# A change to a kernel

A Trainium2 kernel in raw Bass. Each change is traced through the code before it is run; then its result is given, and at the end why.

## The inputs

From the reference program:

~~~python
kernel_name = 'mk_hybrid_d1_jaxref_r4_5c9068'
~~~

The reference program's inputs, by name, type and shape:

~~~text
L0_attn_a_x: float32 [4, 1024, 256]
L0_attn_a_ln_gamma: float32 [256]
L0_attn_a_ln_beta: float32 [256]
L0_attn_a_w_qkv: float32 [256, 768]
L0_attn_a_b_qkv: float32 [768]
L0_attn_a_w_out: float32 [256, 256]
L0_attn_a_b_out: float32 [256]
L0_attn_b_Wk: float32 [64, 256]
L0_attn_b_Wv: float32 [64, 256]
L0_attn_b_Wq: float32 [64, 256]
L0_attn_b_Wo: float32 [256, 64]
L0_attn_b_ckw: float32 [64, 4]
L0_attn_b_ckb: float32 [64]
L0_attn_b_cvw: float32 [64, 4]
L0_attn_b_cvb: float32 [64]
L0_attn_b_cqw: float32 [64, 4]
L0_attn_b_cqb: float32 [64]
L0_attn_b_mW1: float32 [64, 64]
L0_attn_b_mW2: float32 [64, 64]
L0_attn_b_aW: float32 [64, 256]
L0_attn_b_ab: float32 [64]
L0_attn_b_eW: float32 [64, 256]
L0_attn_b_eb: float32 [64]
L0_attn_b_tW: float32 [64, 256]
L0_attn_b_tb: float32 [64]
L0_attn_b_norm_g: float32 [256]
L0_attn_b_gW: float32 [256, 256]
L0_attn_b_gb: float32 [256]
L0_ffn_weight: float32 [256, 256]
~~~

## The kernel

This version passes the check below. Parts that the changes do not touch are left out, as marked.

~~~python
from collections import namedtuple
from contextlib import ExitStack
import numpy as np
import concourse.bass as bass
from concourse import mybir
ALU = mybir.AluOpType
ACT = mybir.ActivationFunctionType
AX = mybir.AxisListType
F32 = mybir.dt.float32
F32R = mybir.dt.float32r
P = 128
B, T, C = 4, 1024, 256
TOK = B * T
H, HD = 16, 16
CH = C // P
CHUNK = 512
NCH = TOK // CHUNK
TPC = CHUNK // P
NT = TOK // P
# ... lines 20 to 23 left out
        self.eng, self.sem, self.base, self.k = eng, sem, 0, 0
# ... lines 25 to 34 left out
NCOLS = 20
# ... lines 36 to 39 left out
def moments(dve, steps, src, stats, mv, ready, passed):
# ... lines 41 to 45 left out
    for i in range(n):
        ins = dve.bn_aggr(mv[:, i, :], stats[:, i, :])
    ins.then_inc(ready, 1)
def normalise(dve, src, mv, rstd, dst, ready):
    n = src.shape[1]
    for i in range(n):
        ins = dve.tensor_scalar(dst[:, i, :], src[:, i, :], mv[:, i, 0:1], rstd[:, i:i + 1], ALU.subtract, ALU.mult)
    ins.then_inc(ready, 1)
# ... lines 54 to 60 left out
def inverse_deviation(pool, steps, var, const, tmp, rstd, ready):
    steps.did(pool.tensor_tensor(tmp, var, scalar(const, S_LN_EPS, tmp.shape), ALU.add))
    steps.settle()
    pool.tensor_tensor(rstd, tmp, scalar(const, S_MINUS_HALF, rstd.shape), ALU.pow).then_inc(ready, 1)
# ... lines 65 to 73 left out
HP = GH // 2
# ... lines 75 to 87 left out
def load_stacks(sp, qk_parts, stacks, g, slot):
    for qk, stack, part in ((0, stacks["q"], Q_PART), (1, stacks["k"], K_PART)):
        src = qk_parts[qk, bass.ds(g * CG, CG)].rearrange("(hp par d) a t -> par d a hp t", par=2, d=HD)
        for par, base in enumerate(BASES):
            for i in range(PAIRS):
                sp.dma_start(stack[slot][base + i * HD:base + (i + 1) * HD], src[par][:, part[i]]).then_inc(stacks["loaded"][slot], 16)
def project(nc, cols, rows, const, w, qk_parts, stacks, v_all, x_all, heads):
    with ExitStack() as ctx:
# ... lines 96 to 99 left out
        def sem(name):
            sems.append(nc.alloc_semaphore("p1_" + name))
            return sems[-1]
# ... lines 103 to 107 left out
        stats, mv = sb("stats", [P, NCH, TPC, 6]), sb("mv", [P, NCH, TPC, 2])
        ln_mul, ln_add = sb("ln_mul", [P, 2]), sb("ln_add", [P, 2])
        tmp, rstd = sb("var_eps", [P, NCH, 2, TPC]), sb("rstd", [P, NCH, 2, TPC])
        shift, gain = sb("shift", [P, NCH, TPC]), sb("gain", [P, NCH, TPC])
# ... lines 112 to 114 left out
        ps_t = ctx.enter_context(nc.psum_tensor("ps_t", [P, CH, CHUNK], F32))
# ... lines 116 to 124 left out
        own, passed, var_ready, rstd_ready, sums_ready = map(sem, ("vector_steps", "passed", "variance", "rstd", "gain_and_shift"))
# ... lines 126 to 128 left out
        x_c = w["x"].rearrange("(n i p) c -> n p i c", i=TPC, p=P)
# ... lines 130 to 132 left out
        def _(sp):
            for n in range(NCH):
                sp.dma_start(x_all[:, tiles(n)], x_c[n]).then_inc(x_in[n], 16)
# ... lines 136 to 161 left out
        def _(pool):
            made = Steps(pool, consts)
            steps = Steps(pool, pool_own)
            ident, i2 = const["ident"], const["ident2"]
            for tile, value in ((ident[:], 0.0), (ones[:], 1.0), (ln_mul[:, 0:1], 1.0), (ln_mul[:, 1:2], 1.0 + LN_EPS),
# ... lines 167 to 171 left out
            made.did(pool.affine_select(out=ident[:], in_=ident[:], compare_op=ALU.not_equal, fill=1.0, base=0,
                                        pattern=[[-1, P]], channel_multiplier=1))
            made.did(pool.memset(const["zeros"][:], 0.0))
            def deviation(n):
                pool.wait_ge(var_ready, n + 1)
                v = mv[:, n, :, 1].unsqueeze(1).to_broadcast([P, 2, TPC])
# ... lines 178 to 182 left out
                pool.tensor_tensor(rstd[:, n], tmp[:, n], scalar(const, S_MINUS_HALF, [P, 2, TPC]), ALU.pow).then_inc(rstd_ready, 1)
                pool.wait_ge(rstd_ready, n + 1)
                pool.tensor_tensor(gain[:, n], rstd[:, n, 0], scalar(const, S_ONE, [P, TPC]), ALU.add).then_inc(sums_ready, 1)
                steps.did(pool.tensor_tensor(tmp[:, n, 0], mv[:, n, :, 0], rstd[:, n, 0], ALU.mult))
                steps.settle()
                pool.tensor_tensor(shift[:, n], scalar(const, S_ZERO, [P, TPC]), tmp[:, n, 0], ALU.subtract).then_inc(sums_ready, 1)
# ... lines 189 to 200 left out
            for lo in (0, HALF):
                part = slice(lo, lo + HALF)
                made.did(pool.affine_select(out=i2[part], in_=i2[part], compare_op=ALU.not_equal, fill=1.0, base=0,
# ... lines 204 to 216 left out
        def _(dve):
            steps, ternary = Steps(dve, own), Steps(dve, ternary_steps)
            def norm(n):
                dve.wait_ge(x_in[n], 16)
                moments(dve, steps, x_all[:, tiles(n)], stats[:, n], mv[:, n], var_ready, passed)
            def put_h(n):
# ... lines 223 to 225 left out
                normalise(dve, x_all[:, tiles(n)], mv[:, n], rstd[:, n, 1], h[n % 2], h_ready)
            def lower_weights():
                dve.wait_ge(vec_in, 16)
                dve.wait_ge(consts, 11)
                for c in range(CH):
                    dve.tensor_scalar(beta[:, c], ones[:], cols[:, COL_BETA + c:COL_BETA + c + 1], None, ALU.mult).then_inc(beta_ready, 1)
                for c in range(CH):
                    dve.wait_ge(whi_ready, c + 1)
                    dve.scalar_tensor_tensor(out=r32(wq_lo[:, c]), in0=wq[:, c], scalar=cols[:, COL_GAMMA + c:COL_GAMMA + c + 1],
# ... lines 235 to 241 left out
            def column_bias():
                dve.wait_ge(col_bias, 1)
                dve.tensor_tensor(cols[:, COL_BQK:COL_BQK + 4], cols[:, COL_BQK:COL_BQK + 4], ps_v[:, 0, 1, 0:4], ALU.add).then_inc(col_biased, 1)
# ... lines 245 to 249 left out
            def left(n, j):
                dve.wait_ge(hi_ready, 4 * n + j + 1)
                dve.scalar_tensor_tensor(out=r32(parts[:, n % 2, j, 1]), in0=ps_qk[:, j], scalar=cols[:, COL_BQK + j:COL_BQK + j + 1],
# ... lines 253 to 301 left out
        def _(act):
            act.dma_start(cols[:], w["cols"]).then_inc(vec_in, 16)
# ... lines 304 to 312 left out
            def plus_y(n):
                act.wait_ge(sums_ready, 2 * n + 2)
                act.wait_ge(h_ready, n + 1)
                for i in range(TPC):
                    at = x_all[:, TPC * n + i]
                    ins = act.activation(at, at, ACT.Identity, bias=shift[:, n, i:i + 1], scale=gain[:, n, i:i + 1])
                ins.then_inc(x_taken, 1)
            def splits(n):
                for j in range(4):
# ... lines 322 to 324 left out
                    act.activation(r32(parts[:, n % 2, j, 0]), ps_qk[:, j], ACT.Identity,
                                   bias=cols[:, COL_BQK + j:COL_BQK + j + 1]).then_inc(hi_ready, 1)
# ... lines 327 to 330 left out
            for c in range(CH):
                act.activation(r32(wq_hi[:, c]), wq[:, c], ACT.Identity, scale=cols[:, COL_GAMMA + c:COL_GAMMA + c + 1]).then_inc(whi_ready, 1)
# ... lines 333 to 342 left out
        def _(pe):
            def transposes(n):
# ... lines 345 to 347 left out
                for c in range(CH):
                    for i in range(TPC):
                        ins = pe.transpose(ps_t[:, c, i * P:(i + 1) * P], h[n % 2][:, i, c * P:(c + 1) * P], const["ident"][:])
# ... lines 351 to 420 left out
def attend(nc, rows, const, x_all, qk_parts, stacks, v_all, oT, inverse, heads):
    with ExitStack() as ctx:
        def sb(name, shape, dt=F32):
            return ctx.enter_context(nc.sbuf_tensor(name, shape, dt))
        def sem(name):
            return ctx.enter_context(nc.semaphore("p2_" + name))
# ... lines 427 to 436 left out
        ps_o = ctx.enter_context(nc.psum_tensor("ps_o", [P, CHUNK], F32))
# ... lines 438 to 441 left out
        neg_rows = nc.dram_tensor("neg_rows", (QC, 32, P), F32).ap()
# ... lines 443 to 452 left out
        def _(sp):
            def place_max(g, slot, qc):
# ... lines 455 to 458 left out
                rows_of = neg_rows[qc].rearrange("(a hp par t) q -> par a hp (t q)", a=2, hp=HP, par=2)
                for par, base in enumerate(BASES):
                    sp.dma_start(q_st[slot][base + MROW:base + ROWS, :, qc * CHUNK:(qc + 1) * CHUNK], rows_of[par]).then_inc(m_in[qc], 16)
# ... lines 462 to 581 left out
        def _(pe):
# ... lines 583 to 615 left out
            def weigh_last(g, u, qc, kt, half, first):
                if kt:
                    weigh(g, u, qc, kt - 1, half)
                elif qc:
                    weigh(g, u, 0, KT - 1, half)
                elif not first:
# ... lines 622 to 654 left out
HALF = 64
LO, HI = slice(0, HALF), slice(HALF, P)
MC = 128
NM = T // MC
SMALL_C, SMALL_E, SMALL_AB, SMALL_F, SMALL_THETA, SMALL_K2 = range(6)
HALO = 3
Mix = namedtuple("Mix", ("on_sync on_gpsimd on_scalar on_vector on_tensor keys_stored scans_stored terms_stored last_terms memory_terms scan_steps mean_ready aqb_ready kq_ready pre sig_ea sig_t vT kce zT hT G aqb kv_c q_c zT_lo eta keep ab C_ z hid ps_p ps_t ps_a states_zeroed th_ready f_ready gates_ready gate_ready th_taken hT_ready gate_taken g_ready kv_taken"))
Remember = namedtuple("Remember", "on_sync on_gpsimd on_scalar on_vector on_tensor")
def mix(ctx, nc, const, cols, oT, inverse, heads, x_all, gate_all, mem, states):
    def sb(name, shape, dt=F32):
        return ctx.enter_context(nc.sbuf_tensor("p3_" + name, shape, dt))
    def sem(name):
        return ctx.enter_context(nc.semaphore("p3_" + name))
# ... lines 668 to 671 left out
    hT, zT, zT_lo = two("hT", [P, CH, CHUNK]), two("zT", [P, CH, CHUNK]), sb("zT_lo", [P, CH, CHUNK])
    z, hid = sb("z", [P, TPC, C]), sb("hid", [P, TPC, C])
    stats, mv = sb("stats", [P, 2, 2, TPC, 6]), sb("mv", [P, 2, 2, TPC, 2])
    rstd, tmp = sb("rstd", [P, 2, 2, TPC]), sb("tmp", [P, 2, 2, TPC])
# ... lines 676 to 687 left out
    ps_a = ctx.enter_context(nc.psum_tensor("p3_a", [P, 2, 2, C], F32))
    ps_t = ctx.enter_context(nc.psum_tensor("p3_t", [P, CH, CHUNK], F32))
    ps_p = ctx.enter_context(nc.psum_tensor("p3_p", [P, 4, CHUNK], F32))
# ... lines 691 to 702 left out
    states_zeroed, zTlo_ready, last_taken = sem("states_zeroed"), sem("zT_lo"), sem("last_columns")
# ... lines 704 to 742 left out
        for it in ITERATIONS:
# ... lines 744 to 797 left out
    def on_gpsimd(pool):
# ... lines 799 to 808 left out
        for before, _, _, part in convolutions:
            pool.memset(before[0][part, 0:HALO], 0.0).then_inc(zeros_set, 1)
        def deviation(n, k, var_ready, ready):
            pool.wait_ge(var_ready, n + 1)
            inverse_deviation(pool, steps, mv[:, n % 2, k, :, 1], const, tmp[:, n % 2, k], rstd[:, n % 2, k], ready)
# ... lines 814 to 817 left out
        for it in ITERATIONS:
# ... lines 819 to 830 left out
    def on_scalar(act, first_sigmoids, first_a_squares, first_e_squares):
        def project_copies(n):
            s = n % 2
            theta_b = cols[HI, COL_THETA_B:COL_THETA_B + 1]
# ... lines 835 to 847 left out
            act.activation(sig_ea[:], ps_p[:, 2], ACT.Sigmoid, bias=cols[:, COL_GATE_B:COL_GATE_B + 1]).then_inc(p_taken, 1)
            act.wait_ge(sig_ready, 2 * n + 1)
            act.activation(sig_t[HI], sig_t[HI], ACT.Sigmoid).then_inc(sig_ready, 1)
        def oldest_taps(n):
            s = n % 2
            act.wait_ge(p_taken, 3 * n + 2)
            if s:
                for before, _, _, part in convolutions:
                    act.activation(before[1][part, 0:HALO], before[0][part, CHUNK:], ACT.Copy).then_inc(halo_set, 1)
# ... lines 857 to 861 left out
            for before, after, col, part in convolutions:
                act.activation(after[s][part], before[s][part, 0:CHUNK], ACT.Identity, bias=cols[part, col + 4:col + 5],
                               scale=cols[part, col:col + 1]).then_inc(pre_ready, 1)
# ... lines 865 to 911 left out
        for it in ITERATIONS:
# ... lines 913 to 953 left out
    def on_vector(dve, first_a, first_errors, first_gradients):
        steps_z, steps_h, steps_c, steps_s = Steps(dve, own_z), Steps(dve, own_h), Steps(dve, own_c), Steps(dve, own_s)
        def add_out(n):
# ... lines 957 to 960 left out
            moments(dve, steps_z, x_of(n), stats[:, n % 2, 0], mv[:, n % 2, 0], var_z, passed)
        def put_z(n):
# ... lines 963 to 965 left out
            normalise(dve, x_of(n), mv[:, n % 2, 0], rstd[:, n % 2, 0], z, z_ready)
        def add_ffn(n):
            dve.wait_ge(z_ready, n + 1)
            for k in range(2):
                dve.wait_ge(f_ready, 2 * n + k + 1)
                dve.tensor_tensor(x_of(n, 2 * k, 2 * k + 2), x_of(n, 2 * k, 2 * k + 2), ps_a[:, k], ALU.add).then_inc(x2_ready, 1)
            dve.wait_ge(x2_ready, 2 * n + 2)
            moments(dve, steps_h, x_of(n), stats[:, n % 2, 1], mv[:, n % 2, 1], var_h, passed)
        def put_h(n):
# ... lines 975 to 977 left out
            normalise(dve, x_of(n), mv[:, n % 2, 1], rstd[:, n % 2, 1], hid, h_ready)
        def tap(n, j):
# ... lines 980 to 984 left out
            for before, after, col, part in convolutions:
                ins = dve.scalar_tensor_tensor(out=after[s][part], in0=before[s][part, j:j + CHUNK], scalar=cols[part, col + j:col + j + 1],
                                               in1=after[s][part], op0=ALU.mult, op1=ALU.add)
# ... lines 988 to 999 left out
        def lower_zT(n):
# ... lines 1001 to 1003 left out
            dve.scalar_tensor_tensor(out=r32(zT_lo[:]), in0=ps_t[:], scalar=const["ternary_scale"][:], in1=zT[n % 2][:],
                                     op0=ALU.mult, op1=ALU.subtract).then_inc(zTlo_ready, 1)
        dve.wait_ge(zeros_set, ZEROS)
        for it in ITERATIONS:
# ... lines 1008 to 1019 left out
            if valid(it + 2):
                add_ffn(it + 2)
# ... lines 1022 to 1039 left out
    def on_tensor(pe, first_keys, first_errors, first_backward):
        ident = const["ident"]
# ... lines 1042 to 1046 left out
        def turn(src, done):
            for c in range(CH):
                for i in range(TPC):
                    ins = pe.transpose(ps_t[:, c, i * P:(i + 1) * P], src[:, i, c * P:(c + 1) * P], ident[:])
            ins.then_inc(done, 1)
        def out_products(n):
            pe.wait_ge(heads["divided"], n + 1)
            for k in range(2):
                if valid(n - 3):
                    pe.wait_ge(gate_taken, 2 * (n - 3) + k + 1)
                elif valid(n - 2):
                    pe.wait_ge(x2_ready, 2 * (n - 2) + k + 1)
                elif n:
                    pe.wait_ge(x1_ready, 2 * (n - 1) + k + 1)
                token_products(k, o[n % 2], w_out, w_ready)
        def ternary_products(k, n):
            for i in range(2 * k, 2 * k + 2):
                for j, rows_j in enumerate((zT[n % 2], zT_lo)):
# ... lines 1065 to 1068 left out
        def ffn_products(n):
            pe.wait_ge(zTlo_ready, n + 1)
# ... lines 1071 to 1082 left out
        def turn_z(n):
# ... lines 1084 to 1086 left out
            elif n:
                pe.wait_ge(zTlo_ready, n)
            turn(z, zT_turned)
        def turn_h(n):
            pe.wait_ge(h_ready, n + 1)
            if valid(n + 1):
                pe.wait_ge(zTlo_ready, n + 2)
# ... lines 1094 to 1108 left out
        def gate_means(n):
            pe.wait_ge(p_taken, 3 * n + 3)
            for j, part in enumerate((LO, HI)):
                pe.matmul(ps_p[:, j], const["mean"][part], sig_ea[part], start=True, stop=True).then_inc(mean_ready, 1)
        def key_products(n):
# ... lines 1114 to 1117 left out
            for i in range(TPC):
                ins = pe.transpose(ps_p[:, 3, i * P:(i + 1) * P], kv_c[s][:, i * P:(i + 1) * P], ident[:])
# ... lines 1120 to 1133 left out
        for it in ITERATIONS:
# ... lines 1135 to 1157 left out
                turn_h(it + 2)
            if valid(it + 4):
                out_products(it + 4)
    return Mix(on_sync, on_gpsimd, on_scalar, on_vector, on_tensor, keys_stored, scans_stored, terms_stored, last_terms, memory_terms, own_s, mean_ready, aqb_ready, kq_ready, pre, sig_ea, sig_t, vT, kce, zT, hT, G, aqb, kv_c, q_c, zT_lo, eta, keep, ab, C_, z, hid, ps_p, ps_t, ps_a, states_zeroed, th_ready, f_ready, gates_ready, gate_ready, th_taken, hT_ready, gate_taken, g_ready, kv_taken)
def remember(ctx, nc, const, rows, w, mem, x_all, gate_all, out, heads, start, m):
    def sb(name, shape, dt=F32):
        return ctx.enter_context(nc.sbuf_tensor("p4_" + name, shape, dt))
    def sem(name):
        return ctx.enter_context(nc.semaphore("p4_" + name))
    def two(name, shape):
        return [sb(f"{name}{s}", shape) for s in range(2)]
    def flat(tile, rows, width, at=0):
        shape = tile.shape
        ap = tile[:]
        if len(shape) == 3:
            ap = ap.rearrange("p a b -> p (a b)")
        ap = ap[:, at:at + rows * width]
        return ap.rearrange("p (a b) -> p a b", a=rows)
    def halves(tile, rows, width):
        return [flat(tile, rows, width, at) for at in (0, rows * width)]
    def blocks(ap, j):
        return ap.rearrange("p b (j n) -> p b j n", j=j)
    w_o, w_t = const["w_o"], const["ternary"]
    kF, aF, ws1, ws2 = start["kF"], start["aF"], [start["ws1"], flat(m.pre[0][0], B, P)], [start["ws2"], flat(m.pre[1][0], B, P)]
    eF, w2, rF = start["eF"], start["w2"], start["rF"]
    vF = [flat(m.sig_ea, B, MC), flat(m.sig_t, B, MC)]
    vT, kce, small = [m.vT[0], flat(m.pre[1][1], B, HALF)], [m.kce[0], flat(m.pre[0][1], B, P)], two("small", [P, B, 6])
    aqb, G, C_, ab = (halves(tile, B, MC) for tile in (m.zT[0], m.zT[1], m.hT[0], m.hT[1]))
    g1, g2 = ([blocks(ap, 2) for ap in halves(tile, B, P)] for tile in heads["o"])
    ace, mixer = (blocks(ap, 2) for ap in halves(heads["inverse"][0], B, P))
    sgF = flat(heads["inverse"][1], B, MC)
    sgT, aT = flat(heads["inverse"][1], B, HALF, B * MC), flat(heads["inverse"][1], B, HALF, B * MC + B * HALF)
    (ds, u), (eT, dz) = halves(m.G[0], B, HALF), halves(m.aqb[0], B, HALF)
    sq, sq_act = flat(m.kv_c[0], B, HALF), m.q_c[0].rearrange("p (j b n) -> p j b n", j=2, b=B)
    sg2, h, hab, G2 = (flat(tile, B, MC) for tile in (m.eta[0], m.keep[0], m.ab[0], m.C_[0]))
    z, junk = m.z, m.hid
    zT, zT_lo = sb("zT", [P, CH, B * P]), m.zT_lo
    norms, factor = sb("norms", [P, 6, B]), sb("factor", [P, B])
    ms, ms_last = sb("ms", [P, 3, B]), sb("ms_last", [P, 3, B])
    moments_of = [(sb("stats" + k, [P, B, 6]), sb("mv" + k, [P, B, 2]), sb("rstd" + k, [P, B]), sb("tmp" + k, [P, B])) for k in ("", "_last")]
    stats, mv, rstd, tmp = moments_of[0]
    shift = sb("shift", [P, B])
    bank = [m.ps_p[:, 0], m.ps_p[:, 1], m.ps_t[:, 0], m.ps_t[:, 1]]
    ps_o, ps_g = m.ps_a, m.ps_p[:, 2:4]
    NEAR = slice(0, B * HALF)
    def cols(b, n):
        return slice(b * n, (b + 1) * n)
    def split(ap):
        return ap.rearrange("p (b n) -> p b n", b=B)
    w_in, set0 = start["weights_loaded"], m.states_zeroed
    keys_in, chain_in, out_in = ([sem(f"{k}{s}") for s in range(2)] for k in ("keys_values", "chain_terms", "output_terms"))
    z_ready, sg_ready, aF_ready, aT_ready = map(sem, ("z1_in_psum", "sigmoids_and_w2", "aF", "aT"))
    p_ready, e_ready, da_ready, slope_ready, lhs_ready = map(sem, ("predictions_in_psum", "eF_and_eT", "da_in_psum", "slope", "mixer_and_ace"))
    squares_a, squares_e, norm_ready, pow_ready, g_ready, st_ready, ws_ready = map(sem, (
        "a_norms", "e_norms", "gradient_norms", "inverse_norms", "gradients", "states_in_psum", "states"))
    z2_ready, sg2_ready, h_ready, ah_ready, G2_ready, hab_ready, r_ready, rF_ready = map(sem, (
        "z2_in_psum", "sigmoid_2", "h", "ah_in_psum", "G2", "h_scaled", "r_in_psum", "rF"))
    o_ready, ms_ready, rms_ready, gated, y_ready = map(sem, ("out_in_psum", "mean_squares", "inverse_rms", "gated", "y"))
    var_ready, rstd_ready, zn_ready, zT_turned, zT_ready, f_ready, x4_ready, x4_out = map(sem, (
        "variance", "rstd", "z", "zT_in_psum", "zT", "ffn_in_psum", "x4", "x4_stored"))
    zTlo_ready, shift_ready = sem("zT_lo"), sem("shift")
    da_taken, passed, gate_ready = sem("da_taken"), sem("passed"), sem("gate_biased")
    NORM_STEPS, WEIGHTS = B + 2, 16 * 2
    own_n, own_s, own_p, own_v, own_a = map(sem, ("norm_steps", "stats_steps", "mean_square_steps", "variance_steps", "slope_steps"))
    out_c = out.rearrange("(b c p) n -> c p b n", b=B, p=P)
    x_c, gate_c = ([a[:].rearrange("p (b c) n -> p c b n", b=B)[:, c] for c in range(NM)] for a in (x_all, gate_all))
    def valid(c):
        return 0 <= c < NM
    LAST = NM - 1
    HB = B // 2
    STEPS = range(NM)
    def part(tile, k):
        return tile if k is None else tile[:, HB * k:HB * (k + 1)]
    def batches(k):
        return range(B) if k is None else range(HB * k, HB * (k + 1))
    def upto(c, k):
        return c + 1 + (k or 0)
    def hidden_ps(k):
        return split(bank[3][:]) if k is None else bank[3 - k][:, 0:HB * MC].rearrange("p (b n) -> p b n", b=HB)
    def out_ps(c):
        return m.ps_p[:, 0:2].rearrange("p k (a n) -> p k a n", a=2) if c == LAST - 1 else ps_o
    def ffn_ps(c):
        return m.ps_p[:, 0:2] if c == LAST - 1 else ps_g
    def ms_of(c):
        return ms_last if c == LAST else ms
    last_zT, last_zT_lo = (halves(tile, CH, HB * P) for tile in (m.zT[0], m.zT[1]))
# ... lines 1244 to 1250 stand in the diff
            return m.rearrange("p (b c) n -> c p b n", b=B)[c]
        return m.rearrange("p (b c n) -> c p b n", b=B, c=NM)[c]
    def on_sync(sp):
        def load_keys(c):
            s = c % 2
            if c > 1:
                sp.wait_ge(ws_ready, 2 * (c - 1))
            kv = terms("kv", c)
            for dst, src in ((kF[s][LO], kv[LO]), (vF[s][HI], kv[HI])):
                sp.dma_start(dst, src).then_inc(keys_in[s], 16)
        def load_chain(c):
            s = c % 2
            if c == 1:
                sp.wait_ge(m.scan_steps, 2 * (NCH - 1) + 1)
            for dst, src in ((vT[s][:], terms("vT", c)), (kce[s][:], terms("kce", c)), (small[s][:], terms("small", c))):
                sp.dma_start(dst, src).then_inc(chain_in[s], 16)
        def load_out(c):
            s = c % 2
            if c > 1:
                sp.wait_ge(r_ready, c - 1)
            for dst, name in ((aqb, "aqb"), (G, "G"), (C_, "C"), (ab, "ab")):
                sp.dma_start(dst[s][:], terms(name, c)).then_inc(out_in[s], 16)
        def store(c):
            sp.wait_ge(x4_ready, 2 * c + 2)
            sp.dma_start(out_c[c], x_c[c]).then_inc(x4_out, 16)
        def first_keys():
            m.keys_stored(sp, 0)
            sp.wait_ge(m.mean_ready, 2 * NCH)
            load_keys(0)
        m.on_sync(sp, first_keys)
        m.terms_stored(sp, 0)
        load_chain(0)
        sp.wait_ge(m.th_ready, NCH)
        load_keys(1)
        load_chain(1)
        m.scans_stored(sp, 0)
        sp.wait_ge(m.f_ready, 2 * NCH)
        sp.wait_ge(m.gates_ready, 2 * NCH)
        load_out(0)
        load_out(1)
        for c in STEPS:
            if c == NM // 2 - 1:
                m.keys_stored(sp, 1)
                m.terms_stored(sp, 1)
                m.scans_stored(sp, 1)
            if c and valid(c + 1):
                load_keys(c + 1)
                load_chain(c + 1)
                load_out(c + 1)
            if c == 0:
                m.last_terms(sp)
            if valid(c - 3):
                store(c - 3)
        store(LAST - 2)
        store(LAST - 1)
        for k in range(2):
            sp.wait_ge(x4_ready, 2 * LAST + k + 1)
            sp.dma_start(part(out_c[LAST], k), part(x_c[LAST], k)).then_inc(x4_out, 16)
        sp.wait_ge(x4_out, 16 * (NM + 1))
    def on_tensor(pe):
        ident = const["ident"]
# ... lines 1312 to 1315 left out
        def c1(c):
# ... lines 1317 to 1320 left out
                pe.wait_ge(da_taken, c)
            each(lambda b: pe.matmul(bank[0][LO, cols(b, MC)], ws1[s][:, b, 0:HALF], kF[s][:, b], start=True, stop=True), z_ready)
            each(lambda b: pe.matmul(bank[1][:, cols(b, HALF)], kF[s][:, b], ws1[s][:, b, 0:HALF], start=True, stop=True), z_ready)
            if c:
                pe.wait_ge(ws_ready, 2 * c)
            each(lambda b: pe.transpose(bank[2][:, cols(b, HALF)], ws2[s][LO, b], ident[LO, 0:HALF]), z_ready)
        def c2(c):
            s = c % 2
            pe.wait_ge(aF_ready, c + 1)
            each(lambda b: pe.matmul(bank[0][HI, cols(b, MC)], ws2[s][:, b, 0:HALF], aF[s][:, b], start=True, stop=True), p_ready)
            pe.wait_ge(sg_ready, 3 * c + 3)
            each(lambda b: pe.matmul(bank[2][:, cols(b, HALF)], aF[s][:, b], ws2[s][:, b, 0:HALF], start=True, stop=True), p_ready)
        def c3(c):
            pe.wait_ge(aT_ready, c + 1)
            pe.wait_ge(e_ready, 2 * c + 1)
            each(lambda b: pe.matmul(bank[1][:, cols(b, HALF)], eF[:, b], w2[:, b], start=True, stop=True), da_ready)
        def c4(c):
            s = c % 2
            pe.wait_ge(lhs_ready, c + 1)
            pe.wait_ge(chain_in[s], 16 * 3 * (c // 2 + 1))
            for j, (lhs, grad, state) in enumerate(((kce[s], g1[s], ws1[s]), (ace, g2[s], ws2[s]))):
                pe.wait_ge(g_ready, 2 * c + j + 1)
                for b in range(B):
                    o_b = bank[2 * j][:, cols(b, P)]
                    lhs_b = lhs[:, b] if j == 0 else lhs[:, b].rearrange("p a n -> p (a n)")
                    pe.matmul(o_b, lhs_b, grad[:, b].rearrange("p a n -> p (a n)"), start=True, stop=False)
                    ins = pe.matmul(o_b, mixer[:, b].rearrange("p a n -> p (a n)"), state[:, b], start=False, stop=True)
                ins.then_inc(st_ready, 1)
        def o1(c, k=None):
            s = c % 2
            pe.wait_ge(out_in[s], 16 * 4 * (c // 2 + 1))
            pe.wait_ge(rF_ready, c)
            pe.wait_ge(g_ready, 2 * c + 2)
            for i, b in enumerate(batches(k)):
                pe.matmul(hidden_ps(k)[:, i], g1[s][:, b].rearrange("p a n -> p (a n)"), G[s][:, b], start=True, stop=False)
                ins = pe.matmul(hidden_ps(k)[:, i], ws1[s][:, b], aqb[s][:, b], start=False, stop=True)
            ins.then_inc(z2_ready, 1)
        def o2(c, k=None):
            pe.wait_ge(h_ready, upto(c, k))
            for i, b in enumerate(batches(k)):
                ins = pe.matmul(hidden_ps(k)[:, i], aF[c % 2][:, b], h[:, b], start=True, stop=True)
            ins.then_inc(ah_ready, 1)
        def o3(c, k=None):
            s = c % 2
            pe.wait_ge(G2_ready, upto(c, k))
            pe.wait_ge(hab_ready, upto(c, k))
            for i, b in enumerate(batches(k)):
                pe.matmul(hidden_ps(k)[LO, i], g2[s][:, b, 0], G2[:, b], start=True, stop=False)
                ins = pe.matmul(hidden_ps(k)[LO, i], ws2[s][:, b, 0:HALF], hab[:, b], start=False, stop=True)
            ins.then_inc(r_ready, 1)
        def o4(c, k=None):
            pe.wait_ge(rF_ready, upto(c, k))
            if c == LAST:
                pe.wait_ge(gated, LAST - 1)
            elif c < LAST - 1:
                pe.wait_ge(gated, c)
            for b in batches(k):
                ins = pe.matmul(out_ps(c)[:, b // 2, b % 2], rF[:, b], w_o[:], start=True, stop=True)
            ins.then_inc(o_ready, 1)
        def turn(c, k=None):
            pe.wait_ge(zn_ready, upto(c, k))
            if c == 0:
                pe.wait_ge(m.g_ready, NCH)
# ... lines 1384 to 1398 stand in the diff
                        ins = pe.matmul(ffn_ps(c)[:, b // 2, cols(b % 2, C)], r32(rows_j[:, g, cols(i, P)]), r32(w_t[:, g]),
                                        start=j == 0 and g == 0, stop=j == 1 and g == CH - 1)
                if b % 2:
                    ins.then_inc(f_ready, 1)
        def first_keys():
            pe.wait_ge(w_in, WEIGHTS)
            pe.wait_ge(set0, 10)
            pe.wait_ge(m.gate_ready, 2 * NCH)
            pe.wait_ge(m.th_taken, NCH - 1)
            pe.wait_ge(m.hT_ready, NCH)
            c1(0)
        m.on_tensor(pe, first_keys, lambda: c2(0), lambda: c3(0))
        for c in STEPS:
            if c == 1:
                pe.wait_ge(m.th_taken, NCH)
                pe.wait_ge(m.gate_taken, 2 * NCH)
            if valid(c - 1):
                o1(c - 1)
            if c:
                c2(c)
            if valid(c - 1):
                o2(c - 1)
            if c:
                c3(c)
            if valid(c - 3):
                turn(c - 3)
            if valid(c - 1):
                o3(c - 1)
            if valid(c - 3):
                ffn(c - 3)
            if valid(c + 1):
                c4(c)
                c1(c + 1)
                if valid(c - 1):
                    o4(c - 1)
        o1(LAST, 0)
        o1(LAST, 1)
        o4(LAST - 1)
        o2(LAST, 0)
        o2(LAST, 1)
        o3(LAST, 0)
        o3(LAST, 1)
        o4(LAST, 0)
        o4(LAST, 1)
        turn(LAST - 2)
        ffn(LAST - 2)
        turn(LAST - 1)
        turn(LAST, 0)
        turn(LAST, 1)
        ffn(LAST - 1)
        ffn(LAST, 0)
        ffn(LAST, 1)
    def on_scalar(act):
        def c1(c):
            act.wait_ge(z_ready, 3 * c + 1)
            act.activation(sgF[LO], split(bank[0][LO]), ACT.Sigmoid).then_inc(sg_ready, 1)
            act.wait_ge(z_ready, 3 * c + 2)
            act.activation(sgT[:], split(bank[1][:, NEAR]), ACT.Sigmoid).then_inc(sg_ready, 1)
            act.wait_ge(z_ready, 3 * c + 3)
            act.activation(w2[HI], split(bank[2][HI, NEAR]), ACT.Copy).then_inc(sg_ready, 1)
# ... lines 1459 to 1462 left out
        def c4(c):
            for j, state in enumerate((ws1, ws2)):
                act.wait_ge(st_ready, 2 * c + j + 1)
                act.activation(state[1 - c % 2][:], split(bank[2 * j][:]), ACT.Copy).then_inc(ws_ready, 1)
        def sigmoid2(c, k=None):
            act.wait_ge(z2_ready, upto(c, k))
            act.activation(part(sg2, k), hidden_ps(k), ACT.Sigmoid).then_inc(sg2_ready, 1)
        def r_out(c, k=None):
            act.wait_ge(r_ready, upto(c, k))
            act.activation(part(rF[LO], k), hidden_ps(k)[LO], ACT.Copy).then_inc(rF_ready, 1)
        def mean_squares(c, k=None):
            act.wait_ge(o_ready, upto(c, k))
            if c:
                act.wait_ge(ms_ready, B * c + HB * (k or 0))
# ... lines 1477 to 1479 left out
        def put_z(c):
            act.wait_ge(shift_ready, 2 * (c - LAST + 2) + 2)
            act.wait_ge(zT_turned, c)
            for b in range(B):
                ins = act.activation(z[:, b], x_c[c][:, b], ACT.Identity, bias=shift[:, b:b + 1], scale=rstd[:, b:b + 1])
            ins.then_inc(zn_ready, 1)
        def copy_zT(c, k=None):
            act.wait_ge(zT_turned, upto(c, k))
            if c == LAST - 1:
                act.wait_ge(f_ready, 2 * c)
            act.activation(r32(turned(zT, last_zT, k)), turned_ps(c, k), ACT.Identity, scale=const["ternary_scale"][:]).then_inc(zT_ready, 1)
# ... lines 1491 to 1525 left out
    def on_gpsimd(pool):
# ... lines 1527 to 1553 left out
        def scale_h(c, k=None):
            pool.wait_ge(h_ready, upto(c, k))
            if c:
                pool.wait_ge(r_ready, c)
            pool.tensor_tensor(part(hab, k), part(h, k), part(ab[c % 2], k), ALU.mult).then_inc(hab_ready, 1)
        def bias_gate(c):
# ... lines 1560 to 1562 left out
            pool.tensor_tensor(gate_c[c], gate_c[c], rows[:, ROW_GB:ROW_GB + 1].to_broadcast([P, B, C]), ALU.add).then_inc(gate_ready, 1)
# ... lines 1564 to 1574 left out
        def deviation(c, k=None):
            _, mv, rstd, tmp = moments_of[c == LAST]
            pool.wait_ge(var_ready, upto(c, k))
            if c == LAST - 1:
                pool.wait_ge(zn_ready, c)
            variance_steps.at(upto(c, k) - 1)
            inverse_deviation(pool, variance_steps, part(mv[:, :, 1], k), const, part(tmp[:], k), part(rstd[:], k), rstd_ready)
        def negative_means(c):
            pool.wait_ge(rstd_ready, c + 1)
            pool.tensor_tensor(tmp[:], mv[:, :, 0], rstd[:], ALU.mult).then_inc(shift_ready, 1)
            pool.wait_ge(shift_ready, 2 * (c - LAST + 2) + 1)
            pool.tensor_tensor(shift[:], scalar(const, S_ZERO, [P, B]), tmp[:], ALU.subtract).then_inc(shift_ready, 1)
# ... lines 1587 to 1611 left out
    def on_vector(dve):
        norm_steps, stat_steps = Steps(dve, own_n), Steps(dve, own_s)
        def c1(c):
            dve.wait_ge(sg_ready, 3 * c + 1)
            dve.tensor_tensor(aF[c % 2][LO], split(bank[0][LO]), sgF[LO], ALU.mult).then_inc(aF_ready, 1)
# ... lines 1617 to 1620 left out
            dve.tensor_tensor(aT[:], split(bank[1][:, NEAR]), sgT[:], ALU.mult).then_inc(aT_ready, 1)
        def c2(c):
            dve.wait_ge(p_ready, 2 * c + 1)
            dve.tensor_tensor(eF[HI], split(bank[0][HI]), vF[c % 2][HI], ALU.subtract).then_inc(e_ready, 1)
            dve.wait_ge(p_ready, 2 * c + 2)
            if c:
                dve.wait_ge(squares_e, B * c)
            else:
                m.terms_stored(dve, 0)
            dve.wait_ge(chain_in[c % 2], 16 * 3 * (c // 2 + 1))
            dve.tensor_tensor(eT[:], split(bank[2][:, NEAR]), vT[c % 2][:], ALU.subtract).then_inc(e_ready, 1)
        def lower_zT(c, k=None):
            dve.wait_ge(zT_ready, upto(c, k))
            dve.scalar_tensor_tensor(out=r32(turned(zT_lo, last_zT_lo, k)), in0=turned_ps(c, k), scalar=const["ternary_scale"][:], in1=turned(zT, last_zT, k),
                                     op0=ALU.mult, op1=ALU.subtract).then_inc(zTlo_ready, 1)
        def c3(c):
            s = c % 2
            norm_steps.at(NORM_STEPS * c)
            dve.wait_ge(squares_a, B * (c + 1))
            dve.wait_ge(squares_e, B * (c + 1))
            norm_steps.did(dve.scalar_tensor_tensor(out=norms[:, 2], in0=norms[:, 0], scalar=0.04, in1=norms[:, 1], op0=ALU.mult, op1=ALU.mult))
            dve.wait_ge(da_ready, c + 1)
            dve.wait_ge(slope_ready, c + 1)
            dve.tensor_tensor(dz[:], split(bank[1][:, NEAR]), ds[:], ALU.mult).then_inc(da_taken, 1)
            dve.wait_ge(da_taken, c + 1)
            norm_steps.settle()
            for b in range(B):
                norm_steps.did(dve.tensor_tensor_reduce(sq[:, b], dz[:, b], dz[:, b], small[s][:, b, SMALL_K2:SMALL_K2 + 1], norms[:, 2, b:b + 1],
                                                        ALU.mult, ALU.add, norms[:, 3, b:b + 1]))
            norm_steps.settle()
            dve.tensor_scalar(norms[:, 4], norms[:, 3], RMS_EPS ** 2, None, ALU.max).then_inc(norm_ready, 1)
            if valid(c - 3):
                lower_zT(c - 3)
            dve.wait_ge(pow_ready, c + 1)
            norm_steps.did(dve.scalar_tensor_tensor(out=factor[:], in0=norms[:, 5], scalar=1.0, in1=small[s][:, :, SMALL_THETA], op0=ALU.min, op1=ALU.mult))
            norm_steps.settle()
            for src, dst in ((dz, g1), (eT, g2)):
                dve.tensor_tensor(dst[s][:], src[:].unsqueeze(2).to_broadcast([P, B, 2, HALF]),
                                  factor[:].unsqueeze(2).unsqueeze(3).to_broadcast([P, B, 2, HALF]), ALU.mult).then_inc(g_ready, 1)
        def o1(c, k=None):
            dve.wait_ge(sg2_ready, upto(c, k))
            if c:
                dve.wait_ge(hab_ready, c)
            dve.tensor_tensor(part(h, k), hidden_ps(k), part(sg2, k), ALU.mult).then_inc(h_ready, 1)
        def o2(c, k=None):
            dve.wait_ge(ah_ready, upto(c, k))
            dve.tensor_tensor(part(G2, k), hidden_ps(k), part(C_[c % 2], k), ALU.mult).then_inc(G2_ready, 1)
        def scale_output(c, k=None):
            dve.wait_ge(rms_ready, c + 1)
            dve.wait_ge(gate_ready, c + 1)
            for b in batches(k):
                ins = dve.scalar_tensor_tensor(out=gate_c[c][:, b], in0=out_ps(c)[:, b // 2, b % 2], scalar=ms_of(c)[:, 2, b:b + 1], in1=gate_c[c][:, b],
                                               op0=ALU.mult, op1=ALU.mult)
            ins.then_inc(gated, 1)
        def add_output(c, k=None):
            dve.wait_ge(gated, upto(c, k))
            dve.tensor_tensor(part(x_c[c], k), part(x_c[c], k), part(gate_c[c], k), ALU.add).then_inc(y_ready, 1)
        def statistics(c, k=None):
            stats, mv, _, _ = moments_of[c == LAST]
            stat_steps.at(B * c + HB * (k or 0))
            dve.wait_ge(y_ready, upto(c, k))
            if 0 < c < LAST:
                dve.wait_ge(zn_ready, c)
            moments(dve, stat_steps, part(x_c[c], k), part(stats, k), part(mv, k), var_ready, passed)
# ... lines 1685 to 1693 stand in the diff
                x_k = x_c[c][:, 2 * i:2 * i + 2]
                dve.tensor_tensor(x_k, x_k, ffn_ps(c)[:, i].rearrange("p (a n) -> p a n", a=2), ALU.add).then_inc(x4_ready, 1)
        m.on_vector(dve, lambda: c1(0), lambda: c2(0), lambda: c3(0))
        for c in STEPS:
            if c:
                c1(c)
            if valid(c - 3):
                put_z(c - 3)
            if valid(c - 1):
                o1(c - 1)
            if c:
                c2(c)
            if valid(c - 1):
                o2(c - 1)
            if c:
                c3(c)
            if valid(c - 3):
                add_ffn(c - 3)
            if valid(c - 2):
                scale_output(c - 2)
                if valid(c + 1):
                    add_output(c - 2)
                    statistics(c - 2)
        o1(LAST, 0)
        o1(LAST, 1)
        o2(LAST, 0)
        o2(LAST, 1)
        add_output(LAST - 2)
        statistics(LAST - 2)
        scale_output(LAST - 1)
        add_output(LAST - 1)
        scale_output(LAST, 0)
        scale_output(LAST, 1)
        statistics(LAST - 1)
        add_output(LAST, 0)
        add_output(LAST, 1)
# ... lines 1730 to 1738 stand in the diff
        add_ffn(LAST - 1)
        add_ffn(LAST, 0)
        add_ffn(LAST, 1)
    return Remember(on_sync, on_gpsimd, on_scalar, on_vector, on_tensor)
def mix_and_remember(nc, const, cols, rows, w, oT, inverse, heads, x_all, gate_all, mem, out):
    with ExitStack() as ctx:
        def sb(name, shape):
            return ctx.enter_context(nc.sbuf_tensor("p4_" + name, shape, F32))
        start = {k: [sb(f"{k}{i}", [P, B, MC]) for i in range(2)] for k in ("kF", "aF")}
        start.update(ws1=sb("ws1", [P, B, P]), ws2=sb("ws2", [P, B, P]), eF=sb("eF", [P, B, MC]), w2=sb("w2", [P, B, HALF]), rF=sb("rF", [P, B, MC]))
        start["weights_loaded"] = ctx.enter_context(nc.semaphore("p4_weights_loaded"))
        states = (start["ws1"][HI], start["ws2"][HI], start["kF"][0][HI], start["kF"][1][HI], start["aF"][0][HI], start["aF"][1][HI],
                  start["eF"][LO], start["w2"][LO], start["rF"][HI], const["w_o"][HI])
        first = mix(ctx, nc, const, cols, oT, inverse, heads, x_all, gate_all, mem, states)
        then = remember(ctx, nc, const, rows, w, mem, x_all, gate_all, out, heads, start, first)
        block = ctx.enter_context(nc.Block())
        @block.sync
        def _(sp):
            for tile, name in ((start["ws1"], "m1T"), (start["ws2"], "m2T")):
                sp.dma_start(tile[LO].rearrange("p b (j n) -> p (b j) n", j=2),
                             w[name].unsqueeze(1).to_broadcast([HALF, 2 * B, HALF])).then_inc(start["weights_loaded"], 16)
            then.on_sync(sp)
        @block.gpsimd
        def _(pool):
            first.on_gpsimd(pool)
            then.on_gpsimd(pool)
        @block.scalar
        def _(act):
            then.on_scalar(act)
        @block.vector
        def _(dve):
            then.on_vector(dve)
        @block.tensor
        def _(pe):
            then.on_tensor(pe)
_INS = ["x", "w_qkv", "cols", "row_vectors", "w_ffn", "w_out", "w_p", "w_gate", "w_o", "m1T", "m2T"]
def build(nc, t, out):
    with ExitStack() as ctx:
        def sb(name, shape, dt=F32):
            return ctx.enter_context(nc.sbuf_tensor(name, shape, dt))
        def dram(name, shape, dt=F32):
            return nc.dram_tensor(name, shape, dt).ap()
        cols, rows, x_all = sb("cols", [P, NCOLS]), sb("rows", [P, 4, C]), sb("x_all", [P, NT, C])
        const = {"ident": sb("ident", [P, P]), "minus_ident": sb("minus_ident", [P, P]), "ident2": sb("ident2", [P, HALF]),
                 "zeros": sb("zeros", [P, MC]), "mean": sb("mean", [P, P]), "scalars": sb("scalars", [P, len(SCALARS)]),
                 "ab_init": sb("ab_init", [P, 1]), "signed_mean": sb("signed_mean", [P, 1]), "ternary": sb("ternary", [P, CH, C]), "ternary_scale": sb("ternary_scale", [P, 1]),
                 "w_out": sb("w_out", [P, CH, C]), "w_p": sb("w_p", [P, CH, 3 * P]), "w_gate": sb("w_gate", [P, CH, C]), "w_o": sb("w_o", [P, C])}
        qk_parts = dram("qk_parts", (2, B * C, PARTS, T))
        oT, inverse = dram("oT", (NG * P, T)), dram("inverse_sums", (B * H, T))
        heads = {"o": [sb(f"heads{i}", [P, CH, CHUNK]) for i in range(2)], "inverse": [sb(f"inverse{i}", [P, CH, CHUNK]) for i in range(2)],
                 "loaded": [ctx.enter_context(nc.semaphore(f"heads{i}_loaded")) for i in range(2)],
                 "divided": ctx.enter_context(nc.semaphore("heads_divided"))}
        with ExitStack() as attention:
            v_all = attention.enter_context(nc.sbuf_tensor("v_all", [P, NG, KT, CG], F32))
            stacks = {k: [attention.enter_context(nc.sbuf_tensor(f"{k}_stack{i}", [P, HP, T], F32)) for i in range(SLOTS)] for k in "qk"}
            stacks["loaded"] = [attention.enter_context(nc.semaphore(f"stack{i}_loaded")) for i in range(SLOTS)]
            project(nc, cols, rows, const, t, qk_parts, stacks, v_all, x_all, heads)
# ... lines 1796 to 1799 left out
        mix_and_remember(nc, const, cols, rows, t, oT, inverse, heads, x_all, gate_all, mem, out.rearrange("b t c -> (b t) c"))
_OUTS = [((B, T, C), "float32")]
def lay_out(inp):
# ... lines 1803 to 1807 left out
    cols = np.zeros((P, NCOLS), np.float32)
    for v, at in ((attn("ln_gamma"), COL_GAMMA), (attn("ln_beta"), COL_BETA), (attn("b_qkv")[:2 * C], COL_BQK)):
        cols[:, at:at + v.size // P] = v.reshape(-1, P).T
    for part, at, n in ((LO, COL_KV, "ck"), (HI, COL_KV, "cv"), (LO, COL_Q, "cq")):
        cols[part, at:at + 4] = memo(n + "w")
        cols[part, at + 4] = memo(n + "b")
    for part, at, n in ((LO, COL_GATE_B, "eb"), (HI, COL_GATE_B, "ab"), (HI, COL_THETA_B, "tb")):
        cols[part, at] = memo(n)
    a["cols"] = cols
# ... lines 1817 to 1833 left out
~~~

## The check

Each version is built for the chip and then run in the instruction-level simulator with its race detector on. The run must end, and the outputs must be finite and agree with the reference within bounds. A version can fail by a data race, a semaphore race, a deadlock, NaN or inf, wrong values, a read of memory that it has not written, or a refusal by the build. The simulator fills memory that was never written with NaN and refuses most reads of bytes that still belong to an earlier tile.

## Change 1, to the kernel above

~~~diff
--- before.py
+++ after.py
@@ -1244,7 +1244,9 @@
     def turned(tile, last, k):
         return tile[:] if k is None else last[k]
     def turned_ps(c, k):
-        return ffn_ps(c) if k is None else ps_g[:, k].rearrange("p (g n) -> p g n", g=CH)
+        return ffn_ps(c) if k is None else bank[k][:, 0:CH * HB * P].rearrange("p (g n) -> p g n", g=CH)
+    def rows_of(c):
+        return gate_c[0] if c == LAST else z
     def terms(name, c):
         m = mem[name]
         if len(m.shape) == 3:
@@ -1384,15 +1386,17 @@
                 pe.wait_ge(m.kv_taken, NCH)
             if c == LAST - 1:
                 pe.wait_ge(gated, c + 1)
-            else:
-                pe.wait_ge(x4_ready, 2 * (c if c < LAST else LAST - 1))
+            elif c < LAST:
+                pe.wait_ge(x4_ready, 2 * c)
             for g in range(CH):
                 for i, b in enumerate(batches(k)):
-                    ins = pe.transpose(turned_ps(c, k)[:, g, cols(i, P)], z[:, b, g * P:(g + 1) * P], ident[:])
+                    ins = pe.transpose(turned_ps(c, k)[:, g, cols(i, P)], rows_of(c)[:, b, g * P:(g + 1) * P], ident[:])
             ins.then_inc(zT_turned, 1)
         def ffn(c, k=None):
             pe.wait_ge(zT_ready, upto(c, k))
             pe.wait_ge(zTlo_ready, upto(c, k))
+            if c == LAST:
+                pe.wait_ge(x4_ready, 2 * (LAST - 1))
             for i, b in enumerate(batches(k)):
                 for j, rows_j in enumerate((turned(zT, last_zT, k), turned(zT_lo, last_zT_lo, k))):
                     for g in range(CH):
@@ -1685,9 +1689,9 @@
         def put_z(c, k=None):
             _, mv, rstd, _ = moments_of[c == LAST]
             dve.wait_ge(rstd_ready, upto(c, k))
-            if c:
+            if 0 < c < LAST:
                 dve.wait_ge(zT_turned, c)
-            normalise(dve, part(x_c[c], k), part(mv, k), part(rstd, k), part(z, k), zn_ready)
+            normalise(dve, part(x_c[c], k), part(mv, k), part(rstd, k), part(rows_of(c), k), zn_ready)
         def add_ffn(c, k=None):
             for i in range(2) if k is None else (k,):
                 dve.wait_ge(f_ready, 2 * c + i + 1)
@@ -1730,9 +1734,9 @@
         lower_zT(LAST - 2)
         statistics(LAST, 0)
         statistics(LAST, 1)
-        add_ffn(LAST - 2)
         put_z(LAST, 0)
         put_z(LAST, 1)
+        add_ffn(LAST - 2)
         lower_zT(LAST - 1)
         lower_zT(LAST, 0)
         lower_zT(LAST, 1)
~~~

### Trace

1. The hunks in order.
 - `turned_ps(LAST, k)` moves from `ps_g[:, k]`, which is `m.ps_p[:, 2+k]`, to `bank[k]`, which is `m.ps_p[:, k]`.
 - New `rows_of(c)` gives `gate_c[0]` for LAST, otherwise `z`.
 - `turn` keeps its `x4_ready` wait only for c < LAST-1, and the transposes read `rows_of(c)`.
 - `ffn(LAST, k)` gains `wait_ge(x4_ready, 12)`.
 - `put_z` on the vector queue drops the `zT_turned` wait for LAST and writes `rows_of(c)`.
 - The vector tail places `put_z(LAST, 0/1)` ahead of `add_ffn(LAST - 2)`.

2. Constants: T = 1024 and MC = 128, so NM = 8 and LAST = 7; B = 4, HB = 2, CH = 2. `bank[k][:, 0:CH*HB*P]` is 0:512, all of one 2 KiB fp32 bank. The rearrange gives [P, 2, 256], which fits `cols(i, P)` for i = 0, 1. `gate_c[0]` is [P, 4, 256], so the slice `[:, b, g*P:(g+1)*P]` and `part(..., k)` both match `z` in shape. It is fp32 in SBUF, legal as a transpose input and as a vector output.

3. Is `gate_c[0]` free when `put_z(7, 0)` writes it? Its last printed readers are `scale_output(0)` and `add_output(0)`, both on the vector queue. `statistics(0)` waits `y_ready` 1, which `add_output(0)` raises. The vector engine therefore passes that completion long before chunk 7. The store sends out `x_c`, not `gate_c`. `bias_gate(0)` precedes through `gate_ready`. This place is sound.

4. Does the added wait in `ffn(7, k)` protect `ps_g`? `ffn_ps(7)` is `ps_p[:, 2:4]`, last holding chunk 5's ffn. `add_ffn(5)` raises `x4_ready` to 2*5+2 = 12, and the new wait asks for 12. The old wait in `turn(7)` is replaced by this one. `add_ffn(5)` now follows `put_z(7)`, but its own wait is `f_ready` 11 and 12, from `ffn(5)`, which the tensor queue issues before `turn(6)`. No cycle arises from that order.

5. Counts of `zn_ready`. Each chunk 0 to 6 adds one, and chunk 7 adds two. The scalar queue's `put_z(c)` waits `shift_ready, 2 * (c - LAST + 2) + 2`: for c = 5 that is 2, for c = 6 it is 4. So chunks 5 and 6 are normalised on the scalar engine. The vector loop calls `put_z(c - 3)` for 0 to 4, and its tail calls it for 7. Intended values are scalar 6 and 7, vector 8 and 9.

6. Is the vector increment for chunk 7 ordered after the scalar increment for chunk 6? Before the change, `dve.wait_ge(zT_turned, 7)` did it: `zT_turned` 7 comes from `turn(6)`, which had waited `zn_ready` 7. The new condition `0 < c < LAST` is false for c = 7. What remains is `rstd_ready` 8, then 9. Those come from the pool's `deviation(7, k)`, which waits `var_ready` 8 or 9 and, through `if c == LAST - 1`, has no `zn_ready` wait for c = 7. The moments of chunk 7 also have their own tiles, `moments_of[1]`.

7. Other waits on the vector tail: `lower_zT(5)` needs `zT_ready` 6, from the scalar `copy_zT(5)`. The scalar `put_z(6)` needs `zT_turned` 6, `shift_ready` 4, and then four activations. The scalar queue's tail order and the pool's are left out, but no printed wait between `lower_zT(5)` and `put_z(7, 0)` names the completion of `put_z(6)`.

8. Consequence at the tensor queue: `turn(6)` executes `pe.wait_ge(zn_ready, 7)`. With the count at 6, either the scalar `put_z(6)` or the vector `put_z(7, 0)` can lift it to 7. If the vector is first, `turn(6)` transposes `z` before chunk 6 is in it. The increment and the wait are no longer ordered. Likewise `turn(7, 0)`, waiting for 8, can be met by both vector increments without the scalar one. This is a semaphore race.

9. Is `ps_p[:, 0:2]` free for `turn(7, k)`? `turned_ps(6, None)` is `ffn_ps(6)`, and 6 is LAST-1, so it is `m.ps_p[:, 0:2]`. The tensor tail runs `turn(LAST - 1)`, `turn(LAST, 0)`, `turn(LAST, 1)`, then `ffn(LAST - 1)`. So `turn(7, 0)` overwrites `ps_p[:, 0]` and `turn(7, 1)` overwrites `ps_p[:, 1]`, the same banks that `turn(6)` has just filled.

10. The readers of chunk 6's transposes are the scalar `copy_zT(6)`, waiting `zT_turned` 7 and `f_ready` 12, and the vector `lower_zT(6)`, waiting `zT_ready` 7. `turn(7, 0)` waits only `zn_ready` 8, and `put_z(7, 0)` is issued before `lower_zT(6)`. Nothing makes the overwrite wait for either reader. The Trainium skill's PSUM page states that two engines on one bank and quadrant at once collide and that the hardware does not arbitrate. This is a data race as well, with wrong data likely behind it.

11. Similarly, `ffn(6)` writes `ps_p[:, 0:2]` after waiting `zT_ready` 7 and `zTlo_ready` 7, which cover chunk 6's readers but not the chunk 7 copies of `turned_ps(7, k)`. That is a second overlap on the same banks.

12. Ranking: two faults stand. The `zn_ready` ambiguity is met first along the chain: the unordered increment belongs to `put_z(7, 0)` and the affected wait to `turn(6)`, both ahead of the `turn(7, 0)` write that starts the bank overlap. The removed `zT_turned` wait was the only printed line ordering the two incrementing engines. The forecast is a semaphore race, with the `ps_p[:, 0:2]` data race as the close alternative.

Verdict before the run: it fails with a semaphore race (chance of passing: 3 in 100).

### Result

The version failed with a semaphore race.

~~~text
SemaphoreRace: DVE (I-14088) increments semaphore 219:p4_z from 7 to 8 and is not ordered after PE (I-15657)'s wait for it >= 7, which can be met by Activation (I-13022) (incremented it to 7) and also by this update: on hardware the wait may pass after either.
~~~

## Trying a fix

Steps 6 and 8 found it: `put_z(7, 0)` on DVE raises `p4_z` from 7 to 8, unordered against `turn(6)`'s PE wait for 7, which Activation's `put_z(6)` should meet. DVE must wait for that increment. Steps 9 and 10's bank overlap needs free banks: `bank[3 - k]`.

~~~diff
--- before.py
+++ after.py
@@ -1245,5 +1245,5 @@
         return tile[:] if k is None else last[k]
     def turned_ps(c, k):
-        return ffn_ps(c) if k is None else bank[k][:, 0:CH * HB * P].rearrange("p (g n) -> p g n", g=CH)
+        return ffn_ps(c) if k is None else bank[3 - k][:, 0:CH * HB * P].rearrange("p (g n) -> p g n", g=CH)
     def rows_of(c):
         return gate_c[0] if c == LAST else z
@@ -1692,4 +1692,6 @@
             if 0 < c < LAST:
                 dve.wait_ge(zT_turned, c)
+            elif k == 0:
+                dve.wait_ge(zn_ready, LAST)
             normalise(dve, part(x_c[c], k), part(mv, k), part(rstd, k), part(rows_of(c), k), zn_ready)
         def add_ffn(c, k=None):
~~~

Waiting for `zn_ready` 7 orders both vector increments after the seven that `turn(6)` counts. `bank[3 - k]` held chunk 7's hidden values; `o4(LAST, k)` waits for `rF_ready` 8 and 9 on the tensor queue before the transposes, so every reader is finished. The risk is a cycle in the left-out scalar order: `put_z(6)` must not stand behind work needing `add_ffn(5)`. The printed waits show none, so a pass is likely. Chance of passing: 88 in 100.

The patched version passed the check.

The run confirms that the two hunks together pass; neither was run alone, and the patched version was not run on a chip. The new wait cures the ordering fault. It gives up one overlap: `put_z(7, 0)` can no longer start before the scalar `put_z(6)` ends. The forecast's view of the scalar queue's order rested partly on left-out lines; the pass shows that no deadlock arose.

## Why change 1 failed

The rule comes from the message and from how a wait for at least a count works: an increment that the wait did not count is safe when it is ordered after the wait, or after the increments that the wait counted. Before the change, `dve.wait_ge(zT_turned, 7)` gave the first kind of order, since `turn(6)` raises that count only after its own wait. The repair gives the second.

By the code, a chip could also be harmed: if the vector increment lands first, `turn(6)` transposes `z` before chunk 6 is in it. That order was not run.

The trace in hindsight. The forecast of a semaphore race was right. Steps 5, 6 and 8 decided it, and they hold. Steps 6 and 7 leaned on the left-out order of the pool and scalar tails, and the message confirms that it gives no ordering.

The second fault, in steps 9 to 11, was not reported. The code supports it: `turn(LAST, k)` writes `ps_p[:, 0:2]`, which `turned_ps(6, None)` still occupies, and `ffn(6)` then writes there too. The patched version does not have it. `bank[3 - k]` is in `ps_t`, and the last `hidden_ps` reads there are covered by the `rF_ready` waits of 8 and 9 in `o4(LAST, k)`, ahead of `turn`. Whether the checker would name that overlap was not run.

To carry over. When a wait is dropped before an increment on a semaphore that two engines raise, count which engine supplies each value, and check that every later increment is still ordered after each lower wait or after the increments that this wait counts. When a PSUM destination moves as well, list who still reads the new bank and who writes it next.
